# A change to a kernel

A Trainium2 kernel in raw Bass. Each change is traced through the code before it is run; then its result is given, and at the end why.

## The inputs

From the reference program:

~~~python
kernel_name = 'mk_conv_preact_d2_conv_nchw256_r2_c597e8'
~~~

The reference program's inputs, by name, type and shape:

~~~text
x: float32 [4, 128, 112, 112]
L0_conv_ln_gamma: float32 [128]
L0_conv_ln_beta: float32 [128]
L0_conv_w_qkv: float32 [384, 128]
L0_conv_b_qkv: float32 [384]
L0_conv_w_out: float32 [128, 128]
L0_conv_b_out: float32 [128]
L1_conv_Wqkv: float32 [128, 384]
L1_conv_bqkv: float32 [384]
L1_conv_dw_w: float32 [128, 1, 3, 3]
L1_conv_dw_b: float32 [128]
L1_conv_Wproj: float32 [128, 128]
L1_conv_bproj: float32 [128]
L1_conv_bn1_g: float32 [128]
L1_conv_bn1_b: float32 [128]
L1_conv_bn1_m: float32 [128]
L1_conv_bn1_v: float32 [128]
L1_conv_alpha1: float32 [1]
L1_conv_Wfc1: float32 [128, 1024]
L1_conv_bfc1: float32 [1024]
L1_conv_Wfc2: float32 [1024, 128]
L1_conv_bfc2: float32 [128]
L1_conv_bn2_g: float32 [128]
L1_conv_bn2_b: float32 [128]
L1_conv_bn2_m: float32 [128]
L1_conv_bn2_v: float32 [128]
L1_conv_alpha2: float32 [1]
~~~

## The kernel

This version passes the check below. Parts that the changes do not touch are left out, as marked.

~~~python
from contextlib import ExitStack
import numpy as np
import concourse.bass as bass
from concourse import mybir
F32 = mybir.dt.float32
BF16 = mybir.dt.bfloat16
F32R = mybir.dt.float32r
ALU = mybir.AluOpType
ACT = mybir.ActivationFunctionType
AX = mybir.AxisListType
P = 128
NIMG, C, H, W = 4, 128, 112, 112
HW = H * W
WIN, NH, HD = 8, 8, 16
STRIP_ROWS = WIN
STRIPS = H // STRIP_ROWS
STRIP = STRIP_ROWS * W
GROUP_PAIRS = (4, 3)
GROUP_FIRST = (0, 4)
GROUPS = 2 * STRIPS
NG = NIMG * GROUPS
QUADS = 4
VCOLS = 2 * (HD + 1)
BLOCK_ROWS = 4
BLOCK = BLOCK_ROWS * W
BLOCKS = H // BLOCK_ROWS
NB = NIMG * BLOCKS
CM = 1024
NF = CM // P
QUADS_D = BLOCKS // 4
GN_STRIP = 12
# ... lines 32 to 41 stand in the diff
BIAS_BANKS = (0, 1, 7, 0)
QW = W + 2
RING = 4 * BLOCK_ROWS + 2
KV_CHUNKS = ((0, 2), (2, 2), (4, 2), (6, 1))
TAPS = [(dy, dx) for dy in range(3) for dx in range(3)]
NTAP = len(TAPS)
# ... lines 48 to 51 left out
WMATS = ["wq", "wk", "wv", "wout", "lwq", "lwk", "lwv", "wproj"]
CMATS = ["ident", "gmat", "cmask", "bias_lk", "bias_lv"]
def build(nc, x_d, vec_d, fc1b_d, dw_d, wm_d, cm_d, w1_d, w2_d, sel_d, out_d):
    with ExitStack() as ctx:
        def sb(name, shape, dt=F32, stack=ctx):
            return stack.enter_context(nc.sbuf_tensor(name, shape, dt))
        def sem(name):
            return ctx.enter_context(nc.semaphore(name))
        x1_d = nc.dram_tensor("x1", (NIMG, C, HW), F32, kind="Internal").ap()
        ximg = sb("ximg", [P, HW])
        vec = sb("vec", [P, NVEC])
        fc1b = sb("fc1b", [P, NF])
        dw = sb("dw", [P, 9])
        wm = sb("wm", [P, len(WMATS), P])
# ... lines 66 to 74 stand in the diff
        pws = [sb(f"pw_{n}", [P, 2, P], F32R) for n in ("hi", "lo")]
        ctxs = [sb(f"ctx_{n}", [P, NIMG, P], F32R) for n in ("hi", "lo")]
        ident16 = sb("ident16", [P, P], BF16)
        neghalf = sb("neghalf", [P, 4])
        par = sb("par", [P, 16])
        gst1 = sb("gst1", [P, GROUPS, 6])
# ... lines 81 to 85 left out
        gc = sb("gc", [P, 2, NIMG, 2])
        ctxm = sb("ctxm", [P, P])
        gpar = sb("gpar", [P, NIMG, 2])
        ycon = sb("ycon", [P, NIMG])
        fc1i = sb("fc1i", [P, NF, NIMG])
        sbc = sb("sbc", [P, 2, P])
        def v(name, n=1):
            k = VEC.index(name)
            return vec[:, k:k + n]
        def wmat(name):
            return wm[:, WMATS.index(name), :]
        def cmat(name):
            return cm[:, CMATS.index(name), :]
        PAR = ["bq_s", "bk_lo", "bk_hi", "s1", "B1", "cb", "s2", "B2", "r1", "r2", "K1", "K2"]
        def par_(name):
            k = PAR.index(name)
            return par[:, k:k + 1]
# ... lines 103 to 115 left out
        xns = [sb(f"xn_{n}", [P, 2, 512], F32R, stack_b) for n in ("hi", "lo")]
# ... lines 117 to 127 left out
        w2 = sb("w2", [P, NF, P], F32, stack_s)
        sel_f = sb("sel_f", [P, 4 * P], F32, stack_s)
        stack_s.close()
        tsth = sb("tsth", [P, 2, STRIP], F32R, stack_b)
        tstl = sb("tstl", [P, 2, STRIP], F32R, stack_b)
# ... lines 133 to 157 stand in the diff
        xs_done = sem("xs_done")
        x1_summed = sem("x1_summed")
        x1_stored = sem("x1_stored")
# ... lines 161 to 211 left out
        pad_ready = sem("pad_ready")
        fold_ready = sem("fold_ready")
        bias_mm = sem("bias_mm")
# ... lines 215 to 222 stand in the diff
        weights_hi = sem("weights_hi")
        weights_lo = sem("weights_lo")
        kv_mm = sem("kv_mm")
# ... lines 226 to 230 left out
        o_ready = sem("o_ready")
# ... lines 232 to 234 left out
        proj_mm = sem("proj_mm")
        gpar_ready = sem("gpar_ready")
        t1_ready = sem("t1_ready")
# ... lines 238 to 244 stand in the diff
        scale_mm = sem("scale_mm")
        scale_read = sem("scale_read")
# ... lines 247 to 253 stand in the diff
        y_stored = [sem(f"y_stored{n}") for n in range(2)]
        NCONST = 5 + QUADS
        def windows(s, gg):
            w0, n = 2 * GROUP_FIRST[gg], 2 * GROUP_PAIRS[gg]
            a = ximg[:, bass.ds(s * STRIP, STRIP)]
# ... lines 259 to 262 left out
        def group_loop(eng, step, prologue, epilogue):
            prologue()
            def strip(i, s):
                for gg in range(2):
                    def near(k, g=(i * STRIPS + s) * 2 + gg if isinstance(s, int) else None):
                        return g is None or 0 <= g + k < NG
# ... lines 269 to 276 left out
        def strip_after(i, s, k):
            return (i + 1, s + k - STRIPS) if isinstance(s, int) and s + k >= STRIPS else (i, s + k)
        def strip_back(i, s):
            return (i - 1, STRIPS - 1) if isinstance(s, int) and s == 0 else (i, s - 1)
        def norms_at(i):
            return ((0, i + 1),) * (i + 1 < NIMG) + ((1, i - 1),) * (i > 0)
        def at_norms(i, s):
            return isinstance(s, int) and s == GN_STRIP
        def block_loop(eng, step):
            def four(i, h):
                for u in range(4):
                    def near(k, b=i * BLOCKS + h * 4 + u if isinstance(h, int) else None):
                        return b is None or 0 <= b + k < NB
                    def at(k):
                        b = h * 4 + u + k
                        return (i + b // BLOCKS, b % BLOCKS) if isinstance(h, int) else (i, b)
                    step(i * QUADS_D + h, i * BLOCKS + h * 4 + u, u, near, at)
            for i in range(NIMG):
                four(i, 0)
                with eng.Fori(1, QUADS_D - 2) as h:
# ... lines 297 to 302 stand in the diff
            return ([(RING - 1, 0)] if u == 0 and prev else []) + \
                   ([(0, BLOCK_ROWS - 1)] if u == 3 and after else [])
        def value_blocks(gg):
            n = GROUP_PAIRS[gg]
            for w2 in range(2):
                for s in range(2):
                    src = bank[7][64 * w2:64 * w2 + 64, 0:P * n]\
                        .rearrange("p (t j s d) -> p t j s d", j=QUADS, s=2, d=HD)[:, :, :, s, :]
                    yield vx[64 * s:64 * s + 64, gg, w2:2 * n:2, :, (HD + 1) * s:(HD + 1) * s + HD], src
        def hold(eng):
            eng.sem_inc(waits_passed, 1)
# ... lines 314 to 328 stand in the diff
                sp.dma_start(xs[:], x_d[i + 1, :, bass.ds(n * STRIP, STRIP)]).then_inc(xs_loaded, 16)
            def swap_strip(i, s):
                S = i * STRIPS + s
                sp.wait_ge(x1_summed, S + 1)
                hold(sp)
                sp.dma_start(x1_d[i, :, bass.ds(s * STRIP, STRIP)],
                             ximg[:, bass.ds(s * STRIP, STRIP)]).then_inc(x1_stored, 16)
                sp.wait_ge(x1_stored, S * 16 + 16)
                hold(sp)
                if not (isinstance(s, int) and S == 0):
                    sp.wait_ge(xb_loaded, S * 16)
                hold(sp)
                src = x_d[i + 1] if i + 1 < NIMG else x1_d[0]
                sp.dma_start(ximg[:, bass.ds(s * STRIP, STRIP)],
                             src[:, bass.ds(s * STRIP, STRIP)]).then_inc(xb_loaded, 16)
# ... lines 344 to 364 left out
            def load_next(i, h, sp_, base):
                s = h * 2 + sp_
                if not (isinstance(h, int) and base + h == 0):
                    sp.wait_ge(xl_loaded[sp_], (base + h) * 16)
                hold(sp)
                src = x1_d[i + 1] if i + 1 < NIMG else x1_d[0]
                sp.dma_start(ximg[:, bass.ds(s * STRIP, STRIP)],
                             src[:, bass.ds(s * STRIP, STRIP)]).then_inc(xl_loaded[sp_], 16)
# ... lines 373 to 381 left out
            def store(i, b, bb, B):
                sp.wait_ge(y_ready, B + 1)
                hold(sp)
                sp.dma_start(out_d[i, :, bass.ds(b * BLOCK, BLOCK)], yb[:, bb, :]).then_inc(y_stored[bb], 16)
# ... lines 386 to 392 left out
            for bb in range(2):
                sp.wait_ge(y_stored[bb], 16 * NIMG * STRIPS)
        @block.gpsimd
        def _(pool):
# ... lines 397 to 402 left out
            g.tensor_tensor(par_("r1"), par_("s1"), neghalf[:, 0:1], ALU.pow).then_inc(par_chain, 1)
            g.tensor_tensor(par_("r2"), par_("s2"), neghalf[:, 0:1], ALU.pow).then_inc(par_chain, 1)
# ... lines 405 to 423 left out
            def xn_low(G, gg):
                n = P * GROUP_PAIRS[gg]
                pool.wait_ge(xn_ready, G + 1)
                g.tensor_tensor(xns[1][:, gg, 0:n], xn[:, gg, 0:n], xns[0][:, gg, 0:n].bitcast(F32),
                                ALU.subtract).then_inc(xnl_ready, 1)
# ... lines 429 to 444 left out
            def residual(G, s, gg):
                pool.wait_ge(ob_ready, G + 1)
                hold(pool)
                xw = windows(s, gg)
                g.tensor_tensor(xw, xw, by_window(ob[:, gg, :], gg), ALU.add).then_inc(x1_ready, 1)
# ... lines 450 to 469 left out
            def low_pair(i, h):
                for sp in range(2):
                    for k, (c0, n) in enumerate(STRIP_PARTS):
                        pool.wait_ge(tsth_ready, h * (2 * NP) + (i * STRIPS * NP + sp * NP + k + 1))
                        hold(pool)
                        g.tensor_tensor(tstl[:, sp, c0:c0 + n], ximg[:, bass.ds((h * 2 + sp) * STRIP + c0, n)],
                                        tsth[:, sp, c0:c0 + n].bitcast(F32), ALU.subtract).then_inc(tstl_ready, 1)
            for i in range(NIMG):
                low_pair(i, 0)
                if i == 1:
# ... lines 480 to 489 stand in the diff
                    pool.wait_ge(tap_ready, (B + 1) * NTAP)
# ... lines 491 to 504 stand in the diff
            a = nc.scalar
            act.wait_ge(consts_loaded, 16 * NCONST)
            a.activation(pws[0][:], wm[:, 0:2, :], ACT.Copy).then_inc(weights_hi, 1)
            act.wait_ge(par_ready, 1)
            def late_high():
                act.wait_ge(late_scaled, 1)
                a.activation(w1s[0][:], w1f[:], ACT.Copy)
                a.activation(pjs[0][:], wmat("wproj"), ACT.Copy)
                for k, j in enumerate(SPLIT_J):
                    m = a.activation(w2s[0][:, k, :], w2[:, j, :], ACT.Copy)
                m.then_inc(late_hi, 1)
            def gn_apply(G, image, s, gg):
                if image > 0 and gg == 0:
                    act.wait_ge(xb_loaded, ((image - 1) * STRIPS + s + 1) * 16)
                    hold(act)
                a.activation(by_window(xg[:, gg, :], gg), windows(s, gg), ACT.Identity, bias=gc[:, 0, image, 1:2],
                             scale=gc[:, 0, image, 0:1]).then_inc(xg_ready, 1)
            def xn_evac(G, gg):
                n = P * GROUP_PAIRS[gg]
                act.wait_ge(xnt_mm, G + 1)
                a.activation(xn[:, gg, 0:n], bank[5][:, 0:n], ACT.Identity, bias=v("beta"),
                             scale=v("gamma"))
                a.activation(xns[0][:, gg, 0:n], bank[5][:, 0:n], ACT.Identity, bias=v("beta"),
                             scale=v("gamma")).then_inc(xn_ready, 1)
            def q_evac(G, gg):
                n = P * GROUP_PAIRS[gg]
                act.wait_ge(q_mm, G + 1)
                a.activation(qs[:, gg, 0:n // 64].rearrange("p w q -> p (w q)"), bank[7][:, 0:n], ACT.Identity,
                             bias=par_("bq_s"), scale=float(HD) ** -0.5).then_inc(q_ready, 1)
# ... lines 534 to 547 left out
            def ot_evac(G, gg):
                n = P * GROUP_PAIRS[gg]
                act.wait_ge(ot_mm, G + 1)
                a.activation(ot[:, gg, 0:n], bank[4][:, 0:n], ACT.Identity, bias=v("bv")).then_inc(ot_ready, 1)
# ... lines 552 to 587 left out
            def high_part(i, h, sp, k):
                s = h * 2 + sp
                c0, n = STRIP_PARTS[k]
                if k == 0:
                    if i == 0:
                        act.wait_ge(xb_loaded, ((NIMG - 1) * STRIPS + s + 1) * 16)
                    else:
                        act.wait_ge(xl_loaded[sp], ((i - 1) * (STRIPS // 2) + h + 1) * 16)
                    hold(act)
                a.activation(tsth[:, sp, c0:c0 + n], ximg[:, bass.ds(s * STRIP + c0, n)], ACT.Copy)\
                    .then_inc(tsth_ready, 1)
            def strip_c(S, sp, ahead):
                for cc, (_, n) in enumerate(KV_CHUNKS):
                    act.wait_ge(kv_ready, S * len(KV_CHUNKS) + cc + 1)
                    a.activation(kv[:, sp, cc, 0:n, 0, :], kv[:, sp, cc, 0:n, 0, :], ACT.Relu)\
# ... lines 603 to 608 left out
            for i in range(NIMG):
                def pair(h):
                    ahead = (i, h + 1)
                    if isinstance(h, int) and h == STRIPS // 2 - 1:
                        ahead = (i + 1, 0) if i + 1 < NIMG else None
                    for sp in range(2):
                        strip_c(i * STRIPS + h * 2 + sp, sp, ahead)
                pair(0)
# ... lines 617 to 632 stand in the diff
                for ring, row in ring_copies(u, prev, after):
                    a.activation(oring[:, ring, 1:W + 1], rows[:, row, :], ACT.Copy)
                a.activation(oring[:, ring_rows(u), 1:W + 1], rows, ACT.Copy).then_inc(o_ready, 1)
            def dw_high(B):
                act.wait_ge(tap_ready, (B + 1) * NTAP)
# ... lines 638 to 684 stand in the diff
            t1_high(0, 0)
            act.wait_ge(fc1i_ready, 1)
            block_loop(act, step_d)
# ... lines 688 to 693 stand in the diff
            d.tensor_copy(sel16[:].rearrange("p a b -> p (a b)"), sel_f[:]).then_inc(consts_cast, 1)
            d.tensor_scalar(par_("bq_s"), v("bq"), float(HD) ** -0.5, None, ALU.mult)
            d.tensor_tensor(par_("bk_lo"), v("bk"), v("mask_lo"), ALU.mult)
            d.tensor_tensor(par_("bk_hi"), v("bk"), v("mask_hi"), ALU.mult)
            d.tensor_scalar(par_("s1"), v("v1"), BN_EPS, None, ALU.add).then_inc(par_sq, 1)
            d.tensor_scalar(par_("s2"), v("v2"), BN_EPS, None, ALU.add).then_inc(par_sq, 1)
# ... lines 700 to 704 left out
            d.tensor_tensor(par_("r1"), par_("r1"), v("g1"), ALU.mult)
            d.tensor_tensor(par_("r2"), par_("r2"), v("g2"), ALU.mult).then_inc(par_chain, 1)
            dve.wait_ge(par_chain, 3)
            d.tensor_tensor(par_("B1"), v("m1"), par_("r1"), ALU.mult)
            d.tensor_tensor(par_("B2"), v("m2"), par_("r2"), ALU.mult)
            d.tensor_tensor(par_("s1"), par_("r1"), v("a1"), ALU.add)
            d.tensor_tensor(par_("s2"), par_("r2"), v("a2"), ALU.add).then_inc(par_chain, 1)
            dve.wait_ge(par_chain, 4)
            d.tensor_tensor(par_("B1"), v("b1"), par_("B1"), ALU.subtract)
            d.tensor_tensor(par_("B2"), v("b2"), par_("B2"), ALU.subtract)
            dve.wait_ge(cb_mm, 1)
            d.tensor_tensor(par_("cb"), bank[7][:, 0:1], v("bproj"), ALU.add).then_inc(par_chain, 1)
# ... lines 717 to 721 left out
            d.tensor_tensor(pws[1][:], wm[:, 0:2, :], pws[0][:].bitcast(F32), ALU.subtract).then_inc(weights_lo, 1)
            for k, name in enumerate(("s1", "s2")):
                d.tensor_scalar(obc[:, k, :], cmat("ident"), par_(name), None, ALU.mult)
            d.tensor_scalar(obc[:, 2, :], cmat("ident"), 0.0, 1.0, ALU.mult, ALU.add).then_inc(scale_ready, 1)
# ... lines 726 to 729 left out
            def late_scale():
# ... lines 731 to 733 left out
                d.tensor_tensor(wmat("wproj"), wmat("wproj"), sbc[:, 0, :], ALU.mult).then_inc(late_scaled, 1)
# ... lines 735 to 741 left out
            def norm_moments(kinds):
                for k, image in kinds:
                    if k == 1:
                        dve.wait_ge(x1_summed, (image + 1) * STRIPS)
                    elif image == 0:
                        dve.wait_ge(gst_ready, 1)
                    else:
                        dve.wait_ge(xs_done, image * STRIPS)
                    m = d.bn_aggr(mv[:, k, :], gst1[:] if k == 0 else gst2[:, image % 2])
                m.then_inc(gmv_ready, 1)
            def norm_spread(n, kinds, b):
# ... lines 753 to 757 left out
                d.tensor_tensor(gdev[:, k0:k1], mv[:, k0:k1, 0], gmv[:, k0:k1, 0], ALU.subtract).then_inc(gdev1, 1)
                dve.wait_ge(gdev1, n * 2 + 2)
                d.tensor_tensor(gdev[:, k0:k1], gdev[:, k0:k1], gdev[:, k0:k1], ALU.mult).then_inc(gdev_ready, 1)
            def norm_variance(n, kinds, b):
                k0, k1 = kinds[0][0], kinds[-1][0] + 1
                dve.wait_ge(gvar_mm, n + 1)
                d.scalar_tensor_tensor(gvar[:, k0:k1], bank[b][:, 444 + k0:444 + k1], GN_EPS, gmv[:, k0:k1, 1],
                                       ALU.add, ALU.add).then_inc(gvar_ready, 1)
# ... lines 766 to 785 left out
            def v_evac(G, gg):
                dve.wait_ge(v_mm, G + 1)
                for dst, src in value_blocks(gg):
                    m = d.tensor_copy(dst, src)
# ... lines 790 to 800 left out
            def normalise(G, gg, h):
                k = min(2, GROUP_PAIRS[gg] - 2 * h)
                dve.wait_ge(pv_mm, G * 2 + 2 - h)
                src = bank[6 + h][:, 0:k * QUADS * VCOLS].rearrange("p (t e c) -> p t e c", e=8, c=HD + 1)
                d.reciprocal(rden[:, gg, 2 * h:2 * h + k, :], src[:, :, :, HD]).then_inc(rden_ready, 1)
                dve.wait_ge(rden_ready, G * 2 + 2 - h)
                r = rden[:, gg, 2 * h:2 * h + k, :].unsqueeze(3).to_broadcast([P, k, 8, HD])
                dst = oh[:, gg, 2 * P * h:2 * P * h + P * k].rearrange("p (t e c) -> p t e c", e=8, c=HD)
# ... lines 809 to 815 stand in the diff
                d.tensor_tensor(lws[1][:, i], wsc[:], lws[0][:, i].bitcast(F32), ALU.subtract)
                d.tensor_scalar(obc[:, i, :], cmat("ident"), 0.0, gc[:, 1, i, 1:2], ALU.mult, ALU.add)\
                    .then_inc(fold_ready, 1)
            def fold_bias(i, b):
                dve.wait_ge(bias_mm, i + 1)
                k = CMATS.index("bias_lk")
                d.tensor_tensor(kvb[:, i, :], bank[b][:, 0:2 * P],
# ... lines 823 to 832 stand in the diff
                bn_halves(lambda h: gst1[:, bass.ds(n * 2 + h, 1), :].rearrange("p a c -> p (a c)"), xs)\
                    .then_inc(xs_done, 1)
            def strip_stats(i, s, done):
                dve.wait_ge(x1_ready, done)
                hold(dve)
                bn_halves(lambda h: gst2[:, i % 2, bass.ds(s * 2 + h, 1), :].rearrange("p a c -> p (a c)"),
                          ximg[:, bass.ds(s * STRIP, STRIP)]).then_inc(x1_summed, 1)
# ... lines 840 to 847 left out
            def step(G, i, s, gg, near):
# ... lines 849 to 864 left out
                if i + 1 < NIMG and isinstance(s, int) and s == 0:
# ... lines 866 to 876 left out
                if i + 1 < NIMG:
                    if gg == 0 and not (isinstance(s, int) and (s == 0 or s >= GN_STRIP)):
                        next_stats(i, s + 2)
                    if gg == 1 and isinstance(s, int) and s == 0:
                        next_stats(i, 2)
                if gg == 1 and i == 0 and isinstance(s, int) and s == STRIPS - 1:
                    late_low()
                if gg == 1 and i > 0 and isinstance(s, int) and s == STRIPS - 1:
                    dve.wait_ge(gcoef_ready, i + 2)
                    fold_norm(i - 1)
# ... lines 887 to 895 stand in the diff
            hold(dve)
            norm_moments(((0, 0),))
# ... lines 898 to 900 left out
            def strip_c(i, S, sp):
                for cc, (_, n) in enumerate(KV_CHUNKS):
                    dve.wait_ge(kv_mm, S * len(KV_CHUNKS) + cc + 1)
                    src = bank[2 + cc][:, 0:2 * P * n].rearrange("p (t c) -> p t c", c=2 * P)
                    bias = kvb[:, i:i + 1, :].to_broadcast([P, n, 2 * P])
                    d.tensor_tensor(kv[:, sp, cc, 0:n].rearrange("p t b c -> p t (b c)"), src, bias,
                                    ALU.add).then_inc(kv_ready, 1)
            def context_masked(i):
# ... lines 909 to 912 left out
                d.tensor_tensor(ctxm[:].rearrange("p (j c) -> p j c", j=QUADS), quads,
                                cmat("cmask").rearrange("p (j c) -> p j c", j=QUADS), ALU.mult).then_inc(ctxm_ready, 1)
# ... lines 915 to 917 left out
                d.tensor_tensor(ctxs[1][:, i, :], ctxm[:], ctxs[0][:, i, :].bitcast(F32), ALU.subtract)\
# ... lines 919 to 921 left out
            dve.wait_ge(bias_ready, NIMG - 1)
            for i in range(NIMG):
                def pair(h):
                    for sp in range(2):
                        strip_c(i, i * STRIPS + h * 2 + sp, sp)
                        if i == 0 and isinstance(h, int) and h == 0 and sp == 0:
# ... lines 928 to 938 left out
                if i == 1:
# ... lines 940 to 942 left out
                    dve.wait_ge(bias_ready, NIMG)
                    d.tensor_scalar(gpar[:, :, 0], gc[:, 1, :, 0], par_("s1"), None, ALU.mult)
                    d.tensor_scalar(gpar[:, :, 1], gc[:, 1, :, 1], par_("s1"), par_("K1"), ALU.mult, ALU.add)\
                        .then_inc(gpar_ready, 1)
# ... lines 947 to 960 stand in the diff
                for k in range(k0, k1):
                    dy, dx = TAPS[k]
                    if k == 0:
                        if not first:
                            dve.wait_ge(dwl_ready, B)
                        dve.wait_ge(o_ready, B + 1 if last else B + 2)
                        if last:
                            dve.wait_ge(pad_ready, image + 1)
                    else:
                        dve.wait_ge(tap_ready, B * NTAP + k)
                    src = oring[:, BLOCK_ROWS * u + dy:BLOCK_ROWS * (u + 1) + dy, dx:dx + W]
                    if k == 0:
                        m = d.tensor_scalar(acc, src, dw[:, k:k + 1], None, ALU.mult)
                    else:
                        m = d.scalar_tensor_tensor(acc, src, dw[:, k:k + 1], acc, ALU.mult, ALU.add)
                    m.then_inc(tap_ready, 1)
            def dw_low(B):
# ... lines 978 to 995 stand in the diff
                dve.wait_ge(xw_ready, B + 1)
                dve.wait_ge(ff_mm, B + 1)
# ... lines 998 to 1045 stand in the diff
        def _(pe):
            mm = nc.tensor.matmul
            tr = nc.tensor.transpose
            pe.wait_ge(consts_loaded, 16 * NCONST)
            pe.wait_ge(consts_cast, 1)
            mm(bank[7][:, 0:1], wmat("wproj"), v("dwb"), start=True, stop=True).then_inc(cb_mm, 1)
            pe.wait_ge(scale_ready, 1)
            mm(bank[6][:, 0:2 * P], obc[:, 2, :], obc[:, 0:2, :].rearrange("p a b -> p (a b)"), start=True, stop=True)\
                .then_inc(scale_mm, 1)
            pe.wait_ge(weights_lo, 1)
            def group_means(n, kinds, b):
                k0, k1 = kinds[0][0], kinds[-1][0] + 1
                pe.wait_ge(gmv_ready, n + 1)
                mm(bank[b][:, 440 + 2 * k0:440 + 2 * k1], cmat("gmat"), mv[:, k0:k1, :].rearrange("p k c -> p (k c)"),
                   start=True, stop=True).then_inc(gmean_mm, 1)
            def group_variances(n, kinds, b):
                k0, k1 = kinds[0][0], kinds[-1][0] + 1
                pe.wait_ge(gdev_ready, n + 1)
                mm(bank[b][:, 444 + k0:444 + k1], cmat("gmat"), gdev[:, k0:k1], start=True, stop=True)\
# ... lines 1065 to 1075 left out
            def split_mm(out, w, x, start=True, stop=True):
                mm(out, w[0], x[0], start=start, stop=False)
                mm(out, w[1], x[0], start=False, stop=False)
                return mm(out, w[0], x[1], start=False, stop=stop)
# ... lines 1080 to 1094 left out
            def score_rows(G, gg, reuse):
# ... lines 1096 to 1099 left out
                for w in range(2 * GROUP_PAIRS[gg]):
                    t, w2 = w // 2, w % 2
# ... lines 1102 to 1135 left out
            def out_project(G, gg):
                n = P * GROUP_PAIRS[gg]
                pe.wait_ge(ot_ready, G + 1)
                mm(bank[4][:, 0:n], wmat("wout"), ot[:, gg, 0:n], start=True, stop=True).then_inc(out_mm, 1)
# ... lines 1140 to 1199 left out
            def lkv(i, S, sp, cc):
                t0, n = KV_CHUNKS[cc]
                for t in range(n):
                    c = slice(P * (t0 + t), P * (t0 + t) + P)
                    for k, (x, w) in enumerate(((tsth, lws[0]), (tsth, lws[1]), (tstl, lws[0]))):
                        w = w[:, i]
# ... lines 1206 to 1212 stand in the diff
                for cc, (_, n) in enumerate(KV_CHUNKS):
                    for t in range(n):
                        for j in range(QUADS):
                            c = slice(QUAD * j, QUAD * j + QUAD)
                            m = mm(bank[6 + i % 2][c, 0:QUAD], kv[:, sp, cc, t, 0, c], kv[:, sp, cc, t, 1, c],
                                   start=(first and cc == 0 and t == 0), stop=(last and cc == NK - 1 and t == n - 1),
                                   skip_group_check=True)
                m.then_inc(ctx_mm, 1)
            def strip_c(i, s, sp):
                S = i * STRIPS + s
                start = isinstance(s, int) and s == 0
                for cc in range(NK):
# ... lines 1225 to 1229 left out
                    if cc == CTX_LAG - 1:
                        if not start:
                            if isinstance(s, int) and s == 1 and i > 1:
                                pe.wait_ge(ctxm_ready, i * 3 - 3)
                            contexts(i, S - 1, 1 - sp, first=(isinstance(s, int) and s == 1))
                        elif i > 0:
                            contexts(i - 1, S - 1, 1 - sp, last=True)
            def norm_bias(i, b):
                pe.wait_ge(fold_ready, i * 3 + 3)
                k = WMATS.index("lwk")
                mm(bank[b][:, 0:2 * P], obc[:, i, :], wm[:, k:k + 2, :].rearrange("p a b -> p (a b)"),
                   start=True, stop=True)
                mm(bank[b][:, 2 * P:2 * P + 1], wmat("lwq"), gc[:, 1, i, 1:2], start=True, stop=True)\
# ... lines 1243 to 1246 left out
            for i in range(NIMG):
# ... lines 1248 to 1253 left out
                    group_means(NIMG + 1, ((1, NIMG - 1),), 7)
                    group_variances(NIMG + 1, ((1, NIMG - 1),), 7)
                    pe.wait_ge(gvar_ready, NIMG + 2)
# ... lines 1257 to 1325 stand in the diff
                    shifted_bias()
                if k >= 2:
# ... lines 1328 to 1337 stand in the diff
    grp = np.arange(P) // (C // 32)
    gmat = (grp[:, None] == grp[None, :]).astype(np.float32) * np.float32(0.25)
    head = np.arange(P) // HD
# ... lines 1341 to 1393 left out
~~~

## The check

Each version is built for the chip and then run in the instruction-level simulator with its race detector on. The run must end, and the outputs must be finite and agree with the reference within bounds. A version can fail by a data race, a semaphore race, a deadlock, NaN or inf, wrong values, a read of memory that it has not written, or a refusal by the build. The simulator fills memory that was never written with NaN and refuses most reads of bytes that still belong to an earlier tile. The race detector takes semaphore waits and drains, with what follows from them, as order. Queue order serves between TensorE's matmuls and transposes, except in the row-tile case below; on another engine it does not order a compute instruction's write after an earlier compute instruction's read, whatever the distance. It also counts as data races, when nothing orders them, two engines on one PSUM bank and 32-partition quadrant, reads included; two matmuls from different row tiles of one tiling mode into one bank and quadrant; and two Pool instructions in which different Q7 cores both read or both write the same 16 partitions, the cores being counted from each operand's start partition. A wait on an engine's compute instruction covers its earlier compute instructions. Most reads of SBUF or PSUM bytes last written under another tensor's name are refused, padding included.

## Change 1, to the kernel above

~~~diff
--- before.py
+++ after.py
@@ -32,10 +32,11 @@
 GN_LEAD = 3
 SPLIT_J = (0, 1, 2, 3, 4, 5, 6, 7)
 NS = len(SPLIT_J)
-WHOLE_J = tuple(j for j in range(NF) if j not in SPLIT_J)
-FC1_BANKS = 4
+FC1_BANKS = 3
 FC2_LAG = 4
 CTX_LAG = 2
+X0_FLIGHT = 7
+X0_AHEAD = 4
 QUAD = P // QUADS
 STRIP_PARTS = ((0, 4 * P), (4 * P, STRIP - 4 * P))
 NP = len(STRIP_PARTS)
@@ -66,9 +67,10 @@
         cm = sb("cm", [P, len(CMATS), P])
         w1s = [sb(f"w1_{n}", [P, CM], F32R) for n in ("hi", "lo")]
         w2s = [sb(f"w2_{n}", [P, NS, P], F32R) for n in ("hi", "lo")]
-        lws = [sb(f"lw_{n}", [P, NIMG, 3, P], F32R) for n in ("hi", "lo")]
+        lws = [sb(f"lw_{n}", [P, NIMG, 2, P], F32R) for n in ("hi", "lo")]
+        lwq = sb("lwq", [P, NIMG, P])
         pjs = [sb(f"pj_{n}", [P, P], F32R) for n in ("hi", "lo")]
-        wsc = sb("wsc", [P, 3, P])
+        wsc = sb("wsc", [P, 2, P])
         obc = sb("obc", [P, NIMG, P])
         kvb = sb("kvb", [P, NIMG, 2 * P])
         qb = sb("qb", [P, NIMG])
@@ -133,25 +135,21 @@
         kv = sb("kv", [P, 2, 4, 2, 2, P], F32, stack_b)
         stack_b.close()
         oring = sb("oring", [P, RING, QW])
-        tbh = sb("tbh", [P, 2, BLOCK], F32R)
-        tbl = sb("tbl", [P, 2, BLOCK], F32R)
-        qf = sb("qf", [P, BLOCK])
         qh = sb("qh", [P, 2, BLOCK], F32R)
         ql = sb("ql", [P, 2, BLOCK], F32R)
         dwh = sb("dwh", [P, BLOCK], F32R)
         dwl = sb("dwl", [P, BLOCK], F32R)
-        t1 = sb("t1", [P, 2, BLOCK])
         t1h = sb("t1h", [P, 2, BLOCK], F32R)
         t1l = sb("t1l", [P, 2, BLOCK], F32R)
         xw = sb("xw", [P, 2, BLOCK])
-        hf = sb("hf", [P, 2, BLOCK])
+        hf = sb("hf", [P, NS, BLOCK])
         hh = sb("hh", [P, NS, BLOCK], F32R)
         hl = sb("hl", [P, NS, BLOCK], F32R)
         yb = sb("yb", [P, 2, BLOCK])
         bank = [ctx.enter_context(nc.psum_tensor(f"bank{n}", [P, 512], F32)) for n in range(8)]
         consts_loaded = sem("consts_loaded")
         late_loaded = sem("late_loaded")
-        x0_loaded = [sem(f"x0_loaded{n}") for n in range(2)]
+        x0_loaded = [sem(f"x0_loaded{n}") for n in range(X0_FLIGHT)]
         xb_loaded = sem("xb_loaded")
         xl_loaded = [sem(f"xl_loaded{n}") for n in range(2)]
         xs_loaded = sem("xs_loaded")
@@ -215,8 +213,6 @@
         bias_ready = sem("bias_ready")
         tsth_ready = sem("tsth_ready")
         tstl_ready = sem("tstl_ready")
-        tbh_ready = sem("tbh_ready")
-        tbl_ready = sem("tbl_ready")
         lq_mm = sem("lq_mm")
         qh_ready = sem("qh_ready")
         ql_ready = sem("ql_ready")
@@ -238,7 +234,6 @@
         t1h_ready = sem("t1h_ready")
         t1l_ready = sem("t1l_ready")
         xw_ready = sem("xw_ready")
-        qf_ready = sem("qf_ready")
         fc1i_mm = sem("fc1i_mm")
         fc1i_ready = sem("fc1i_ready")
         scale_ready = sem("scale_ready")
@@ -247,7 +242,6 @@
         late_scaled = sem("late_scaled")
         h_mm = sem("h_mm")
         hf_ready = sem("hf_ready")
-        hh_ready = sem("hh_ready")
         hl_ready = sem("hl_ready")
         ff_mm = sem("ff_mm")
         y_ready = sem("y_ready")
@@ -297,6 +291,10 @@
                     four(i, h)
                 four(i, QUADS_D - 2)
                 four(i, QUADS_D - 1)
+        def fc1_bank(u, j):
+            return bank[(u * NF + j) % FC1_BANKS][:, 0:BLOCK]
+        def fc1_reuse(u, j):
+            return 2 if u == 0 and j < 2 else FC1_BANKS
         def ring_rows(u):
             return slice(1 + BLOCK_ROWS * u, 1 + BLOCK_ROWS * (u + 1))
         def ring_copies(u, prev, after):
@@ -314,15 +312,19 @@
         block = ctx.enter_context(nc.Block())
         @block.sync
         def _(sp):
+            def load_x0(s):
+                if s >= X0_FLIGHT:
+                    sp.wait_ge(x0_loaded[s % X0_FLIGHT], 16)
+                sp.dma_start(ximg[:, s * STRIP:(s + 1) * STRIP],
+                             x_d[0, :, s * STRIP:(s + 1) * STRIP]).then_inc(x0_loaded[s % X0_FLIGHT], 16)
+            for s in range(X0_AHEAD):
+                load_x0(s)
             for dst, src in ((vec, vec_d), (fc1b, fc1b_d), (dw, dw_d), (wm, wm_d), (cm, cm_d)):
                 sp.dma_start(dst[:], src).then_inc(consts_loaded, 16)
             for j in range(QUADS):
                 sp.dma_start(sel_f[32 * j:32 * j + 32, :], sel_d[:, 0:4 * P]).then_inc(consts_loaded, 16)
-            for s in range(STRIPS):
-                if s >= 2:
-                    sp.wait_ge(x0_loaded[s % 2], 16 * (s // 2))
-                sp.dma_start(ximg[:, s * STRIP:(s + 1) * STRIP],
-                             x_d[0, :, s * STRIP:(s + 1) * STRIP]).then_inc(x0_loaded[s % 2], 16)
+            for s in range(X0_AHEAD, STRIPS):
+                load_x0(s)
             sp.dma_start(w1f[:], w1_d).then_inc(late_loaded, 16)
             sp.dma_start(w2[:], w2_d).then_inc(late_loaded, 16)
             def load_xs(i, n):
@@ -480,10 +482,6 @@
                     gn_coef(NIMG + 1, ((1, NIMG - 1),))
                 with pool.Fori(1, STRIPS // 2) as h:
                     low_pair(i, h)
-            def q_round(B, bb):
-                pool.wait_ge(qf_ready, B + 1)
-                hold(pool)
-                g.tensor_copy(qh[:, bb, :], qf[:]).then_inc(qh_ready, 1)
             def step_d(Q, B, u, near, at):
                 i, b = at(0)
                 if isinstance(b, int) and b == BLOCKS - 4:
@@ -491,14 +489,10 @@
                     hold(pool)
                     g.memset(oring[:, 0, :], 0.0)
                     g.memset(oring[:, RING - 1, :], 0.0).then_inc(pad_ready, 1)
-                for k in range(NS):
-                    pool.wait_ge(hh_ready, B * NS + k + 1)
-                    g.tensor_tensor(hl[:, k, :], hf[:, k % 2, :], hh[:, k, :].bitcast(F32),
+                for k, j in enumerate(SPLIT_J):
+                    pool.wait_ge(hf_ready, B * NF + j + 1)
+                    g.tensor_tensor(hl[:, k, :], hf[:, k, :], hh[:, k, :].bitcast(F32),
                                     ALU.subtract).then_inc(hl_ready, 1)
-                    if k == 1 and near(4):
-                        q_round(B + 4, u % 2)
-            for k in range(4):
-                q_round(k, k % 2)
             block_loop(pool, step_d)
         @block.scalar
         def _(act):
@@ -617,16 +611,11 @@
                 with act.Fori(1, STRIPS // 2 - 1) as h:
                     pair(h)
                 pair(STRIPS // 2 - 1)
-            def tb_high(Q, u, B, b, bb):
-                if u % 2 == 0:
-                    act.wait_ge(xl_loaded[u % 4 // 2], ((NIMG - 1) * QUADS_D + Q + u // 4 + 1) * 16)
-                    hold(act)
-                a.activation(tbh[:, bb, :], ximg[:, bass.ds(b * BLOCK, BLOCK)], ACT.Copy).then_inc(tbh_ready, 1)
-            def q_relu(B, image, prev=True, n=4):
+            def q_relu(B, image, bb, n=4):
                 act.wait_ge(lq_mm, B + 1)
-                if prev:
-                    act.wait_ge(ql_ready, B)
-                a.activation(qf[:], bank[n][:, 0:BLOCK], ACT.Relu, bias=qb[:, image:image + 1]).then_inc(qf_ready, 1)
+                p = bank[n][:, 0:BLOCK]
+                a.activation(qh[:, bb, :], p, ACT.Relu, bias=qb[:, image:image + 1])
+                a.activation(p, p, ACT.Relu, bias=qb[:, image:image + 1]).then_inc(qh_ready, 1)
             def o_read(B, u, prev=True, after=True, n=4):
                 act.wait_ge(o_mm, B + 1)
                 rows = bank[n][:, 0:BLOCK].rearrange("p (r c) -> p r c", c=W)
@@ -638,47 +627,33 @@
                 a.activation(dwh[:], bank[5][:, 0:BLOCK], ACT.Copy).then_inc(dwh_ready, 1)
             def t1_high(B, bb):
                 act.wait_ge(t1_ready, B + 1)
-                a.activation(t1h[:, bb, :], t1[:, bb, :], ACT.Copy).then_inc(t1h_ready, 1)
-            def hidden(B, image, j):
-                H = B * NF + j
-                act.wait_ge(h_mm, H + 1)
-                if j not in SPLIT_J:
-                    a.activation(hw[:, WHOLE_J.index(j), :], bank[j % FC1_BANKS][:, 0:BLOCK], ACT.Gelu,
-                                 bias=fc1i[:, j, image:image + 1]).then_inc(hf_ready, 1)
-                    return
-                k = SPLIT_J.index(j)
-                if k >= 2:
-                    act.wait_ge(hl_ready, B * NS + k - 1)
-                a.activation(hf[:, k % 2, :], bank[j % FC1_BANKS][:, 0:BLOCK], ACT.Gelu,
-                             bias=fc1i[:, j, image:image + 1]).then_inc(hf_ready, 1)
-                act.wait_ge(hf_ready, H + 1)
-                a.activation(hh[:, k, :], hf[:, k % 2, :], ACT.Copy).then_inc(hh_ready, 1)
+                a.activation(t1h[:, bb, :], bank[3][:, 0:BLOCK], ACT.Copy).then_inc(t1h_ready, 1)
+            def hidden(B, image, u, j):
+                act.wait_ge(h_mm, B * NF + j + 1)
+                p = fc1_bank(u, j)
+                bias = fc1i[:, j, image:image + 1]
+                a.activation(hh[:, j, :], p, ACT.Gelu, bias=bias)
+                a.activation(hf[:, j, :], p, ACT.Gelu, bias=bias).then_inc(hf_ready, 1)
             def step_d(Q, B, u, near, at):
                 if near(1):
                     dw_high(B + 1)
                 for j in range(NF):
-                    hidden(B, at(0)[0], j)
+                    hidden(B, at(0)[0], u, j)
                     if j == 1 and near(4):
-                        q_relu(B + 4, at(4)[0])
-                    if j == 2 and near(5):
-                        tb_high(Q, u + 5, B + 5, at(5)[1], (u + 1) % 2)
-                    if j == 5 and near(1):
+                        q_relu(B + 4, at(4)[0], u % 2)
+                    if j == 4 and near(1):
                         t1_high(B + 1, (u + 1) % 2)
-                if near(4):
-                    b = at(4)[1]
-                    o_read(B + 4, u, prev=not (isinstance(b, int) and b == 0),
-                           after=not (isinstance(b, int) and b == BLOCKS - 1))
+                    if j == 6 and near(4):
+                        b = at(4)[1]
+                        o_read(B + 4, u, prev=not (isinstance(b, int) and b == 0),
+                               after=not (isinstance(b, int) and b == BLOCKS - 1))
             act.wait_ge(oring_clear, 1)
             act.wait_ge(bias_ready, NIMG)
-            for k in range(2):
-                tb_high(0, k, k, k, k)
-            q_relu(0, 0, prev=False, n=0)
-            tb_high(0, 2, 2, 2, 0)
-            q_relu(1, 0, n=1)
+            q_relu(0, 0, 0, n=0)
+            q_relu(1, 0, 1, n=1)
             for k in range(2, 4):
                 o_read(k - 2, k - 2, prev=False, n=4 + k)
-                tb_high(0, k + 1, k + 1, k + 1, (k + 1) % 2)
-                q_relu(k, 0, n=k)
+                q_relu(k, 0, k % 2, n=k)
             o_read(2, 2, n=6)
             dw_high(0)
             o_read(3, 3, n=7)
@@ -688,6 +663,15 @@
         @block.vector
         def _(dve):
             d = nc.vector
+            def bn_halves(dst, src):
+                for h in range(2):
+                    m = d.bn_stats(dst(h), src[:, h * BLOCK:(h + 1) * BLOCK])
+                return m
+            def x0_stats(s):
+                dve.wait_ge(x0_loaded[s % X0_FLIGHT], 16 * (s // X0_FLIGHT + 1))
+                return bn_halves(lambda h: gst1[:, s * 2 + h, :], ximg[:, s * STRIP:(s + 1) * STRIP])
+            for s in range(X0_AHEAD):
+                x0_stats(s)
             dve.wait_ge(consts_loaded, 16 * NCONST)
             d.tensor_copy(ident16[:], cmat("ident"))
             dve.wait_ge(ones_set, 3)
@@ -809,7 +793,8 @@
                 d.tensor_tensor(dst, src[:, :, :, 0:HD], r, ALU.mult).then_inc(oh_ready[h], 1)
             def fold_norm(i):
                 q = WMATS.index("lwq")
-                d.tensor_scalar(wsc[:], wm[:, q:q + 3, :], gc[:, 1, i, 0:1], None, ALU.mult).then_inc(fold_ready, 1)
+                d.tensor_scalar(wsc[:], wm[:, q + 1:q + 3, :], gc[:, 1, i, 0:1], None, ALU.mult).then_inc(fold_ready, 1)
+                d.tensor_scalar(lwq[:, i, :], wm[:, q, :], gc[:, 1, i, 0:1], None, ALU.mult)
                 dve.wait_ge(fold_ready, i * 3 + 1)
                 d.tensor_copy(lws[0][:, i], wsc[:]).then_inc(fold_ready, 1)
                 dve.wait_ge(fold_ready, i * 3 + 2)
@@ -823,10 +808,6 @@
                                 cm[:, k:k + 2, :].rearrange("p b c -> p (b c)"), ALU.add)
                 d.tensor_tensor(qb[:, i:i + 1], bank[b][:, 2 * P:2 * P + 1], v("blq"), ALU.add)\
                     .then_inc(bias_ready, 1)
-            def bn_halves(dst, src):
-                for h in range(2):
-                    m = d.bn_stats(dst(h), src[:, h * BLOCK:(h + 1) * BLOCK])
-                return m
             def next_stats(i, n):
                 dve.wait_ge(xs_loaded, (i * STRIPS + n + 1) * 16)
                 hold(dve)
@@ -887,9 +868,8 @@
             def epilogue():
                 normalise(NG - 1, 1, 1)
                 normalise(NG - 1, 1, 0)
-            for s in range(STRIPS):
-                dve.wait_ge(x0_loaded[s % 2], 16 * (s // 2 + 1))
-                m = bn_halves(lambda h: gst1[:, s * 2 + h, :], ximg[:, s * STRIP:(s + 1) * STRIP])
+            for s in range(X0_AHEAD, STRIPS):
+                m = x0_stats(s)
             m.then_inc(gst_ready, 1)
             scales_read()
             dve.wait_ge(par_ready, 1)
@@ -947,14 +927,9 @@
                     dve.wait_ge(gpar_ready, 1)
                     d.tensor_scalar(ycon[:], gpar[:, :, 1], par_("s2"), par_("K2"), ALU.mult, ALU.add)\
                         .then_inc(gpar_ready, 1)
-            def tb_low(B, b, bb):
-                dve.wait_ge(tbh_ready, B + 1)
-                d.tensor_tensor(tbl[:, bb, :], ximg[:, bass.ds(b * BLOCK, BLOCK)], tbh[:, bb, :].bitcast(F32),
-                                ALU.subtract)\
-                    .then_inc(tbl_ready, 1)
-            def q_low(B, bb):
+            def q_low(B, bb, n=4):
                 dve.wait_ge(qh_ready, B + 1)
-                d.tensor_tensor(ql[:, bb, :], qf[:], qh[:, bb, :].bitcast(F32), ALU.subtract)\
+                d.tensor_tensor(ql[:, bb, :], bank[n][:, 0:BLOCK], qh[:, bb, :].bitcast(F32), ALU.subtract)\
                     .then_inc(ql_ready, 1)
             def taps(B, u, k0, k1, image, last=False, first=False):
                 acc = bank[5][:, 0:BLOCK].rearrange("p (r c) -> p r c", c=W)
@@ -978,18 +953,21 @@
                 dve.wait_ge(dwh_ready, B + 1)
                 d.tensor_tensor(dwl[:], bank[5][:, 0:BLOCK], dwh[:].bitcast(F32), ALU.subtract)\
                     .then_inc(dwl_ready, 1)
-            def mix(B, image, b, bb):
+            def mix(B, image, b):
                 dve.wait_ge(proj_mm, B + 1)
                 hold(dve)
-                d.scalar_tensor_tensor(t1[:, bb, :], ximg[:, bass.ds(b * BLOCK, BLOCK)], gpar[:, image, 0:1],
-                                       bank[4][:, 0:BLOCK], ALU.mult, ALU.add).then_inc(t1_ready, 1)
-            def skip(B, b, bb):
-                d.scalar_tensor_tensor(xw[:, bb, :], t1[:, bb, :], par_("s2"), ximg[:, bass.ds(b * BLOCK, BLOCK)],
-                                       ALU.mult, ALU.add).then_inc(xw_ready, 1)
+                t = bank[3][:, 0:BLOCK]
+                d.scalar_tensor_tensor(t, ximg[:, bass.ds(b * BLOCK, BLOCK)], gpar[:, image, 0:1], t,
+                                       ALU.mult, ALU.add).then_inc(t1_ready, 1)
             def t1_low(B, bb):
                 dve.wait_ge(t1h_ready, B + 1)
-                d.tensor_tensor(t1l[:, bb, :], t1[:, bb, :], t1h[:, bb, :].bitcast(F32),
+                d.tensor_tensor(t1l[:, bb, :], bank[3][:, 0:BLOCK], t1h[:, bb, :].bitcast(F32),
                                 ALU.subtract).then_inc(t1l_ready, 1)
+            def skip(B, b, bb, reuse=True):
+                if reuse:
+                    dve.wait_ge(y_ready, B - 1)
+                d.scalar_tensor_tensor(xw[:, bb, :], bank[3][:, 0:BLOCK], par_("s2"),
+                                       ximg[:, bass.ds(b * BLOCK, BLOCK)], ALU.mult, ALU.add).then_inc(xw_ready, 1)
             def finish(B, image, S, bb, reuse):
                 if reuse:
                     dve.wait_ge(y_stored[bb], S * 16)
@@ -998,48 +976,40 @@
                 d.scalar_tensor_tensor(yb[:, bb, :], bank[6 + bb][:, 0:BLOCK], ycon[:, image:image + 1],
                                        xw[:, bb, :], ALU.add, ALU.add).then_inc(y_ready, 1)
             def step_d(Q, B, u, near, at):
-                if near(-1):
-                    finish(B - 1, at(-1)[0], Q * 2 + (u - 1) // 2, (u + 1) % 2, near(-3))
                 if near(1):
                     dw_low(B + 1)
                 def taps_ahead(k0, k1):
                     if near(2):
                         image, b = at(2)
                         taps(B + 2, (u + 2) % 4, k0, k1, image, isinstance(b, int) and b == BLOCKS - 1)
-                taps_ahead(0, 3)
+                taps_ahead(0, 4)
                 if near(4):
                     q_low(B + 4, u % 2)
-                taps_ahead(3, 5)
+                taps_ahead(4, 5)
                 if near(1):
-                    mix(B + 1, *at(1), (u + 1) % 2)
-                if near(5):
-                    tb_low(B + 5, at(5)[1], (u + 1) % 2)
-                taps_ahead(5, 7)
+                    mix(B + 1, *at(1))
+                taps_ahead(5, 6)
+                if near(-1):
+                    finish(B - 1, at(-1)[0], Q * 2 + (u - 1) // 2, (u + 1) % 2, near(-3))
                 if near(1):
                     t1_low(B + 1, (u + 1) % 2)
-                    skip(B + 1, at(1)[1], (u + 1) % 2)
-                taps_ahead(7, NTAP)
+                    skip(B + 1, at(1)[1], (u + 1) % 2, near(-1))
+                taps_ahead(6, NTAP)
             dve.wait_ge(gpar_ready, 2)
-            for b in range(2):
-                tb_low(b, b, b)
             context_masked(NIMG - 1)
-            q_low(0, 0)
-            tb_low(2, 2, 0)
-            q_low(1, 1)
-            tb_low(3, 3, 1)
-            q_low(2, 0)
+            for k in range(3):
+                q_low(k, k % 2, n=k)
             taps(0, 0, 0, NTAP, 0, first=True)
-            tb_low(4, 4, 0)
-            q_low(3, 1)
+            q_low(3, 1, n=3)
             dve.wait_ge(fc1i_mm, 1)
             d.tensor_tensor(fc1i[:], bank[0][:, 0:NF * NIMG].rearrange("p (j i) -> p j i", i=NIMG),
                             fc1b[:].unsqueeze(2).to_broadcast([P, NF, NIMG]), ALU.add).then_inc(fc1i_ready, 1)
             dw_low(0)
             taps(1, 1, 0, 4, 0)
-            mix(0, 0, 0, 0)
+            mix(0, 0, 0)
             taps(1, 1, 4, NTAP, 0)
             t1_low(0, 0)
-            skip(0, 0, 0)
+            skip(0, 0, 0, False)
             block_loop(dve, step_d)
             finish(NB - 1, NIMG - 1, NIMG * STRIPS - 1, 1, True)
         @block.tensor
@@ -1206,7 +1176,7 @@
                         if cc % 2 == 0 and t == 0 and k == 2:
                             pe.wait_ge(tstl_ready, S * NP + cc // 2 + 1)
                         m = mm(bank[2 + cc][:, 2 * P * t:2 * P * t + 2 * P], x[:, sp, c],
-                               w[:, 1:3, :].rearrange("p a b -> p (a b)"), start=(k == 0), stop=(k == 2))
+                               w.rearrange("p a b -> p (a b)"), start=(k == 0), stop=(k == 2))
                 m.then_inc(kv_mm, 1)
             def contexts(i, S, sp, first=False, last=False):
                 pe.wait_ge(krel_ready, S * NK + NK)
@@ -1257,69 +1227,64 @@
                 if i == 1:
                     norm_bias(NIMG - 1, BIAS_BANKS[NIMG - 1])
             contexts(NIMG - 1, NIMG * STRIPS - 1, 1, last=True)
-            def lq(B, image, bb, n=4):
-                pe.wait_ge(tbh_ready, B + 1)
-                pe.wait_ge(tbl_ready, B + 1)
-                split_mm(bank[n][:, 0:BLOCK], [w[:, image, 0, :] for w in lws],
-                         [tbh[:, bb, :], tbl[:, bb, :]]).then_inc(lq_mm, 1)
+            def lq(Q, u, B, image, b, n=4):
+                if u % 2 == 0:
+                    pe.wait_ge(xl_loaded[u % 4 // 2], ((NIMG - 1) * QUADS_D + Q + u // 4 + 1) * 16)
+                    hold(pe)
+                mm(bank[n][:, 0:BLOCK], lwq[:, image, :], ximg[:, bass.ds(b * BLOCK, BLOCK)], start=True, stop=True)\
+                    .then_inc(lq_mm, 1)
             def attention_out(B, image, bb, n=4):
                 pe.wait_ge(ql_ready, B + 1)
                 split_mm(bank[n][:, 0:BLOCK], [c[:, image, :] for c in ctxs], [qh[:, bb, :], ql[:, bb, :]])\
                     .then_inc(o_mm, 1)
-            def project(B):
+            def project(B, reuse=True):
                 pe.wait_ge(dwl_ready, B + 1)
-                split_mm(bank[4][:, 0:BLOCK], [w[:] for w in pjs], [dwh[:], dwl[:]])\
+                if reuse:
+                    pe.wait_ge(xw_ready, B)
+                split_mm(bank[3][:, 0:BLOCK], [w[:] for w in pjs], [dwh[:], dwl[:]])\
                     .then_inc(proj_mm, 1)
-            def fc1(B, bb, j):
-                if j >= FC1_BANKS:
-                    pe.wait_ge(hf_ready, B * NF + j - FC1_BANKS + 1)
-                out = bank[j % FC1_BANKS][:, 0:BLOCK]
+            def fc1(B, u, j, reuse):
+                if reuse:
+                    pe.wait_ge(hf_ready, B * NF + j - fc1_reuse(u, j) + 1)
                 if j == 0:
                     pe.wait_ge(t1l_ready, B + 1)
-                split_mm(out, [x[:, P * j:P * j + P] for x in w1s], [t1h[:, bb, :], t1l[:, bb, :]])\
+                split_mm(fc1_bank(u, j), [x[:, P * j:P * j + P] for x in w1s], [t1h[:, u % 2, :], t1l[:, u % 2, :]])\
                     .then_inc(h_mm, 1)
             def fc2(B, bb, j):
                 out = bank[6 + bb][:, 0:BLOCK]
                 first, last = j == 0, j == NF - 1
-                if j in SPLIT_J:
-                    k = SPLIT_J.index(j)
-                    pe.wait_ge(hl_ready, B * NS + k + 1)
-                    m = split_mm(out, [w[:, k, :] for w in w2s], [hh[:, k, :], hl[:, k, :]],
-                                 start=first, stop=last)
-                else:
-                    pe.wait_ge(hf_ready, B * NF + j + 1)
-                    m = mm(out, w2[:, j, :], hw[:, WHOLE_J.index(j), :], start=first, stop=last)
+                k = SPLIT_J.index(j)
+                pe.wait_ge(hl_ready, B * NS + k + 1)
+                m = split_mm(out, [w[:, k, :] for w in w2s], [hh[:, k, :], hl[:, k, :]], start=first, stop=last)
                 if last:
                     m.then_inc(ff_mm, 1)
             def step_d(Q, B, u, near, at):
                 bb = u % 2
                 for j in range(NF):
-                    fc1(B, bb, j)
+                    fc1(B, u, j, near(-1) or j >= FC1_BANKS)
                     if j >= FC2_LAG:
                         fc2(B, bb, j - FC2_LAG)
-                    if j == 1 and near(4):
+                    elif near(-1):
+                        fc2(B - 1, 1 - bb, j + NF - FC2_LAG)
+                    if j == 0 and near(4):
                         pe.wait_ge(o_ready, B + 4)
-                        lq(B + 4, at(4)[0], bb)
-                    if j == 5 and near(1):
-                        if near(4):
-                            pe.wait_ge(qf_ready, B + 5)
+                        lq(Q, u + 4, B + 4, *at(4))
+                    if j == 2 and near(1):
                         project(B + 1)
-                if near(4):
-                    pe.wait_ge(t1_ready, B + 2)
-                    attention_out(B + 4, at(4)[0], bb)
-                for j in range(NF - FC2_LAG, NF):
-                    fc2(B, bb, j)
+                    if j == 5 and near(4):
+                        attention_out(B + 4, at(4)[0], bb)
             def shifted_bias():
                 pe.wait_ge(gpar_ready, 1)
-                pe.wait_ge(qf_ready, 1)
+                pe.wait_ge(ql_ready, 1)
                 for j in range(NF):
                     for k in range(2):
                         m = mm(bank[0][:, NIMG * j:NIMG * (j + 1)], w1s[k][:, P * j:P * j + P].bitcast(F32),
                                gpar[:, :, 1], start=(k == 0), stop=(k == 1))
                 m.then_inc(fc1i_mm, 1)
             pe.wait_ge(late_lo, 1)
-            lq(0, 0, 0, n=0)
-            lq(1, 0, 1, n=1)
+            pe.wait_ge(bias_ready, NIMG)
+            lq(0, 0, 0, 0, 0, n=0)
+            lq(0, 1, 1, 0, 1, n=1)
             pe.wait_ge(ctxm_ready, NIMG * 3)
             for k in range(4):
                 if k == 2:
@@ -1328,10 +1293,13 @@
                     pe.wait_ge(o_ready, k - 1)
                 attention_out(k, 0, k % 2, n=6 + k % 2)
                 if k < 2:
-                    lq(k + 2, 0, k % 2, n=k + 2)
-            project(0)
+                    lq(0, k + 2, k + 2, 0, k + 2, n=k + 2)
+            project(0, reuse=False)
             pe.wait_ge(fc1i_ready, 1)
+            pe.wait_ge(o_ready, 4)
             block_loop(pe, step_d)
+            for j in range(NF - FC2_LAG, NF):
+                fc2(NB - 1, 1, j)
 _HEAD_ORDER = np.concatenate([np.arange(HD) + HD * (j + 4 * s) for j in range(QUADS) for s in range(2)])
 def _constants():
     eye = np.eye(P, dtype=np.float32)
~~~

### Trace

1. The diff, in order.
- Constants: `FC1_BANKS` goes from 4 to 3, `X0_FLIGHT=7` and `X0_AHEAD=4` are new, `WHOLE_J` goes.
- SBUF: `lws` shrinks to 2 matrices, `lwq` is new (F32), `wsc` shrinks, `tbh/tbl/qf/t1` go, `hf` grows to 8 slots.
- Semaphores: `x0_loaded` becomes 7; `tbh_ready/tbl_ready/qf_ready/hh_ready` go.
- Helpers `fc1_bank` and `fc1_reuse` appear.
- SP: four x0 strips go ahead of the constants.
- Pool: `q_round` goes; the `hl` subtraction waits on `hf_ready`.
- ACT: `tb_high` goes; `q_relu` writes `qh` and then its PSUM bank in place; `t1_high` reads bank 3; `hidden` writes `hh` and `hf`.
- DVE: early `x0_stats`, the `lwq` fold, `q_low` from PSUM, `mix` in place in bank 3, `skip` and `finish` moved.
- PE: `lkv` slice, fp32 `lq`, `project` in bank 3, `fc1` bank rotation, `fc2` tail carried into the next block.

2. x0 loads. There are 112/8 = 14 strips. Strips 0..6 go out with no wait. Strip 7 waits `x0_loaded[0] >= 16`, and strip 13 waits `x0_loaded[6] >= 16`. DVE waits 16 for s=0..6 and 32 for s=7..13. At most one DMA is in flight per semaphore, so each count names one DMA, as the Trainium skill asks for DMA semaphores. Closed.

3. Space. Persistent: -4096 (`lws`) +2048 (`lwq`) -512 (`wsc`). Late phase: -7168 -1792 -3584 +10752. The total falls by 4352 bytes, so it fits wherever the old one did.

4. `lwq`. `fold_norm` writes `lwq[:, i, :]` before the later `fold_ready` and `bias_ready` increments on DVE. PE has `pe.wait_ge(bias_ready, NIMG)` before the first `lq`, so all four images are covered. `lq` takes F32 on both sides and writes 448 fp32 columns in one bank. `lws[:, i]` now holds two matrices and `lkv` flattens exactly those to 256 columns. Closed.

5. `fc1` rotation. u=0 uses banks 0,1,2,0,1,2,0,1; u=1 starts at bank 2; u=2 at bank 1; u=3 at bank 0 and ends 0,1 for j=6,7. The next u=0 has j=0 on bank 0, last used two tiles earlier, and j=1 on bank 1, also two earlier. `return 2 if u == 0 and j < 2 else FC1_BANKS` matches that. For j=2 the distance is 5 and the wait is for 3, which is stricter. At B=0, bank 0 is covered by `fc1i_ready`, and banks 1 and 2 by `ql_ready` in `attention_out(1)` and `attention_out(2)`. Closed.

6. Are `hh[:, j]` and `hf[:, j]` overwritten too early in block B? ACT waits `h_mm >= B*8+j+1`. Before fc1(B,0) PE has issued fc2(B-1,0..3); before fc1(B,1), also fc2(B-1,4); before fc1(B,4), all of fc2(B-1). So fc2(B-1,j) always precedes fc1(B,j), and it waited `hl_ready`, which covers Pool's reads. Pool's write of `hl[:, k]` waits `hf_ready`, which follows that same `h_mm`. No hazard.

7. Bank 6+bb. fc2(B,0) needs finish(B-2) to have read the bank. In DVE step B-1, `finish(B - 2)` stands before `t1_low(B)`, and fc1(B,0) waits `t1l_ready >= B+1`. At B=0, `pe.wait_ge(o_ready, 4)` covers the prologue reads. Closed.

8. Bank 3. `project(B+1)` waits `xw_ready >= B+1`, so skip(B) has read the bank; DVE queue order then puts t1_low(B) before that increment, and `t1l_ready` needed `t1h_ready`. `mix` waits `proj_mm`; `t1_high` waits `t1_ready`; `t1_low` waits `t1h_ready`. `skip` overwrites `xw[:, bb, :]` after `dve.wait_ge(y_ready, B - 1)`, so finish(B-2) has completed. Ordered by semaphores throughout.

9. Liveness. In step B PE's lq at j=0 needs o_read(B+3), which ACT does after j=6 of step B-1, following attention_out(B+3) at j=5 of that step. project at j=2 needs dw_low(B+1), early in DVE's step. finish(B-1) needs fc2(B-1,7), issued at j=3. attention_out(B+4) at j=5 needs q_low(B+4), after ACT's j=1. In the prologue, q_relu(2) and q_relu(3) need lq(2) and lq(3), issued at k=0 and k=1. No cycle shows.

10. `q_relu`, the new pair on ACT:
`a.activation(qh[:, bb, :], p, ACT.Relu, bias=...)`
`a.activation(p, p, ACT.Relu, bias=...).then_inc(qh_ready, 1)`
For k=0, p is bank 0, columns 0..447, on all partitions. The first instruction reads all of p and carries no increment. The second writes all of p. Does anything order that write after the read?

11. The only wait, `act.wait_ge(lq_mm, B + 1)`, stands before both. No semaphore is raised by the first instruction, and no wait or drain stands between them. The check says that queue order on an engine other than TensorE does not order a write after an earlier read. The Trainium skill calls the ScalarE queue strict FIFO, and says back-to-back ACTIVATEs overlap by about 93 ns; neither is a completion wait between the two. The second instruction reading p itself orders nothing with the first one's read.

12. Does the kernel treat such pairs as needing a wait elsewhere? `taps` has `dve.wait_ge(dwl_ready, B)` before DVE rewrites bank 5, which its own `dw_low` had read, and `skip` has the `y_ready` wait of step 8. Both guard a same-engine write after read. `q_relu` has no counterpart. The old one read the bank once and wrote `qf`, so no write to the bank existed. If the order held, the values would be right: `ql = relu - qh`, with `qh` the rounded relu.

13. Weighing. Steps 2 to 9 close. The unordered pair of steps 10 and 11 occurs at the first `q_relu(0, 0, 0, n=0)` and again in every block, on every schedule, over the same 448 columns. Values and liveness look sound, so the forecast is a data race on PSUM bank 0 between ACT's read and ACT's in-place write.

Verdict before the run: it fails with a data race (chance of passing: 10 in 100).

### Result

The version passed the check. It also gave the right result on a Trainium2 chip.

## Why change 1 passed

A near version failed with a data race:

~~~text
RaceCondition: Single-core race (core 0)
WRITE(xw) without proper synchronization with prior op READ(xw) which is DVE instruction #3245, but this WRITE is only synchronized with DVE instructions through #3243.
Prior Instruction I-9448 : DVE TensorScalarPtr wait:S[ff_mm]>=1 out=[dt.float32@yb_set:[[896, 128], [1, 448]]] in=[dt.float32@bank6_set:[[512, 128], [1, 448]], dt.float32@ycon_set:[[4, 128], [1, 1]], dt.float32@xw_set:[[896, 128], [1, 448]]] op0=AluOpType.add reverse0=False op1=AluOpType.add reverse1=False apply_transpose=False is_tensor_scalar_addr=False is_scalar_tensor_tensor=True is_tensor_tensor_scan=False negate_second_output=False  update:S[y_ready]++1
[cut]
~~~

From that version to this one:

~~~diff
--- before.py
+++ after.py
@@ -964,5 +964,7 @@
                 d.tensor_tensor(t1l[:, bb, :], bank[3][:, 0:BLOCK], t1h[:, bb, :].bitcast(F32),
                                 ALU.subtract).then_inc(t1l_ready, 1)
-            def skip(B, b, bb):
+            def skip(B, b, bb, reuse=True):
+                if reuse:
+                    dve.wait_ge(y_ready, B - 1)
                 d.scalar_tensor_tensor(xw[:, bb, :], bank[3][:, 0:BLOCK], par_("s2"),
                                        ximg[:, bass.ds(b * BLOCK, BLOCK)], ALU.mult, ALU.add).then_inc(xw_ready, 1)
@@ -992,5 +994,5 @@
                 if near(1):
                     t1_low(B + 1, (u + 1) % 2)
-                    skip(B + 1, at(1)[1], (u + 1) % 2)
+                    skip(B + 1, at(1)[1], (u + 1) % 2, near(-1))
                 taps_ahead(6, NTAP)
             dve.wait_ge(gpar_ready, 2)
@@ -1008,5 +1010,5 @@
             taps(1, 1, 4, NTAP, 0)
             t1_low(0, 0)
-            skip(0, 0, 0)
+            skip(0, 0, 0, False)
             block_loop(dve, step_d)
             finish(NB - 1, NIMG - 1, NIMG * STRIPS - 1, 1, True)
~~~

The near version's run shows the place that broke. `skip` rewrites `xw[:, bb, :]`, which `finish` two blocks earlier read, both on DVE. The check does not let queue order put that write after the read.

In the message the read is #3245, a `finish` with `wait:S[ff_mm]>=1`, hence `finish(0)`; the write is likely `skip(2)`. In `step_d`, `mix`, one tap and `finish` are consecutive. So #3243 is likely `mix`, which the wait on `t1h_ready` in `t1_low` covers by way of ACT. Nothing covered `finish`.

This version adds `dve.wait_ge(y_ready, B - 1)` to `skip`. In step B the call is `skip(B + 1, ...)`, so the wait is `y_ready >= B`, and `finish(B - 1)` supplies that B-th increment. `near(-1)` drops the wait at block 0, and `skip(0, 0, 0, False)` drops it in the prologue; those are the first writes of slots 1 and 0.

The pair in `q_relu` also passes: the second activation writes `p` but reads the same bytes itself. Likely the detector then holds that newer ACT read as the one to check. No printed line or message proves this. That the chip gave the right result is a separate fact, for that run.

The trace in hindsight. The forecast drawn from steps 10 and 11 went wrong, on `a.activation(p, p, ACT.Relu, ...)` after `a.activation(qh[:, bb, :], p, ...)`. Step 11 said that the second instruction's read of `p` "orders nothing", and took the check's sentence on a write after an earlier read to cover an in-place write. The check's wording does read that way; the run shows that the pair is not reported.

Step 12 supported it with unlike cases: `taps` at k=0 and `skip` overwrite bytes that they do not read. The printed code could have shown that difference, though not how the detector treats it. Step 13's "on every schedule" was therefore too sure.

The other steps recount correctly: -4352 bytes, the `fc1` bank distances 2 and 5, and the `hh` reuse. Step 8 found the line that decides the near version, the `y_ready` wait, and read it rightly.

To carry over. When `finish` moves to just before a `skip` that reuses its `xw` slot on the same engine, check that a semaphore wait covers the read. Do not carry that rule with certainty to an instruction that reads the very bytes it overwrites in place.
